# A change to a kernel

A Trainium2 kernel in raw Bass. Each change is traced through the code before it is run; then its result is given, and at the end why.

## The inputs

From the reference program:

~~~python
kernel_name = 'mk_decoder_preln_d1_seqx_r4_1f12a7'
~~~

The reference program's inputs, by name, type and shape:

~~~text
x: float32 [4, 1024, 256]
ctx_1024: float32 [4, 77, 256]
itok_BxS_1_4095: int32 [4, 1024]
L0_attn_in_proj_w: float32 [1024, 256]
L0_attn_conv_w: float32 [512, 1, 4]
L0_attn_x_proj_w: float32 [96, 512]
L0_attn_dt_proj_w: float32 [512, 64]
L0_attn_dt_proj_b: float32 [512]
L0_attn_A_log: float32 [512, 16]
L0_attn_D: float32 [512]
L0_attn_out_proj_w: float32 [256, 512]
L0_xattn_Wq: float32 [256, 256]
L0_xattn_bq: float32 [256]
L0_xattn_Wk: float32 [256, 256]
L0_xattn_bk: float32 [256]
L0_xattn_Wv: float32 [256, 256]
L0_xattn_bv: float32 [256]
L0_xattn_Wo: float32 [256, 256]
L0_xattn_bo: float32 [256]
L0_ffn_gate_w: float32 [8, 256]
L0_ffn_gate_up_w: float32 [8, 2048, 256]
L0_ffn_down_w: float32 [8, 256, 1024]
~~~

## The kernel

This version passes the check below. Parts that the changes do not touch are left out, as marked.

~~~python
import numpy as np
import concourse.bass as bass
from concourse import mybir
from collections import namedtuple
from contextlib import ExitStack
F32, BF16, I32, U32 = mybir.dt.float32, mybir.dt.bfloat16, mybir.dt.int32, mybir.dt.uint32
ACT = mybir.ActivationFunctionType
ALU = mybir.AluOpType
AXX = mybir.AxisListType.X
P = 128
BANK = 512
EPS = 1e-5
EXP_LIMIT = 30.0
EXP_LN = "natural_log_exp_and_others"
# ... lines 15 to 21 stand in the diff
        ("m_bxT", 6144), ("m_a_ring", 3072), ("m_delta1", 2048), ("m_uT1", 2048), ("m_c_bc", 8192),
        ("m_h_ring", 4096), ("m_xc", 2048), ("m_hc_ring", 4096), ("m_zT0", 2048), ("m_zT1", 2048), ("m_ygT", 2048),
        ("m_w_x", 512), ("m_w_dt", 512), ("m_xd_rows", 512), ("m_x_res", 1024), ("m_w_out", 1024), ("m_diag", 512),
        ("m_ident", 128), ("m_wconv", 16), ("m_negA", 64), ("m_dvec", 8), ("m_xd_bias", 8), ("m_stats", 24),
        ("m_mv", 8), ("m_rstd", 8), ("m_nmean", 8), ("m_tail", 16), ("m_tail_sum", 16), ("m_tail_tmp", 16),
        ("m_bT", 128), ("m_carry", 64),]
ATTENTION_MAP = {
    "m_w_in": [
# ... lines 30 to 39 left out
    "m_bxT": [
        ("t_xn", 1024), ("t_xnT", 1024), ("t_q", 1024), ("t_q_rot", 1024), ("t_rope_a", 512), ("t_rope_b", 512),
        ("t_xn2T", 1024),],
    "m_a_ring": [
# ... lines 44 to 51 left out
        ("t_xn2s", 2048),],
    "m_zT1": [
        ("t_xa2", 1024), ("t_xa3", 1024), ("t_xa4", 1024),],
    "m_w_x": [
# ... lines 56 to 67 stand in the diff
            at_name += width
    return found, at
# ... lines 70 to 77 stand in the diff
    R = dtproj_w.shape[0]
    KD = DM // P
    KE = ED // P
    CT = BANK
    TI = CT // P
    HALVES = T // CT
    NCH = NB * HALVES
    STEPS = N * KE
    TOTAL = NCH * STEPS
# ... lines 87 to 90 left out
    G = 4
    NG = N // G
    xv = x.rearrange("b (c i p) d -> (b c) p i d", p=P, i=TI)
    x1v = x1.rearrange("b (c i p) d -> (b c) p i d", p=P, i=TI)
# ... lines 95 to 104 stand in the diff
        w_dt = place("m_w_dt", [R + 1, ED])
        w_out = place("m_w_out", [P, KE, DM])
        wconv = place("m_wconv", [P, KE, KC])
        negA = place("m_negA", [P, KE, N])
        dvec = place("m_dvec", [P, KE])
# ... lines 110 to 129 left out
        bxT = place("m_bxT", [P, BXT, TI, ED])
        a_ring = place("m_a_ring", [P, A_RING, CT])
        h_ring = place("m_h_ring", [P, 2, KE, CT])
        hc_ring = place("m_hc_ring", [P, HC, 2, CT])
# ... lines 134 to 140 stand in the diff
        blank, blanked, diag_ready = sem("m_blank"), sem("m_blanked"), sem("m_diag_ready")
        negA_ready = sem("m_negA_ready")
        ln_step, log_done, rstd_ready, xn_ready = sem("m_ln_step"), sem("m_log_done"), sem("m_rstd_ready"), sem("m_xn_ready")
        xt_done, in_done, z_done = sem("m_xt_done"), sem("m_in_done"), sem("m_z_done")
# ... lines 145 to 169 left out
        def bank(kind, c, i=0):
            return ps[:, J + bank_of[kind][i], :]
# ... lines 172 to 175 left out
        def slots(body, attend):
            for h in range(-2, NCH + 1):
                for s in range(STEPS):
                    body(h, s, STEPS * h + s, 0 <= h + 1 < NCH, 0 <= h < NCH, h - 1 >= 0)
                    for g in ATTEND_AT.get((h - NCH, s), ()):
                        attend(g)
            for g in range(0, parts.last):
# ... lines 183 to 196 left out
        block = ctx.enter_context(nc.Block())
        @block.sync
        def _(sp):
            sp.dma_start(x_in[:], xv[0]).then_inc(x_loaded, 16)
            sp.dma_start(ident[:], ident_c).then_inc(w_in_loaded, 16)
            sp.dma_start(w_in[:], in_w.rearrange("(c p) e -> p c e", p=P)).then_inc(w_in_loaded, 16)
            xw = xproj_w.rearrange("(c p) f -> p c f", p=P)
            for dst, src in [(wconv[:], conv_w.rearrange("(c p) k -> p c k", p=P)),
# ... lines 205 to 207 left out
                             (w_dt[0:R, :], dtproj_w), (w_dt[R:R + 1, :], dtproj_b),
                             (negA[:], a_log.rearrange("(c p) n -> p c n", p=P)), (dvec[:], d_vec),
                             (w_out[:], out_w.rearrange("(c p) d -> p c d", p=P))]:
                sp.dma_start(dst, src).then_inc(consts, 16)
            def c_rows(h):
                return c_rows_dram[(h + 1) // HALVES, :, ((h + 1) % HALVES) * CT:((h + 1) % HALVES + 1) * CT]
            def load_c(h, g):
                if h >= 0:
                    sp.wait_ge(hc_done, (STEPS * h + (g + 1) * G * KE) // 2)
# ... lines 217 to 219 left out
            for h in range(-1, NCH + 1):
# ... lines 221 to 224 left out
                if h == NCH - 1:
# ... lines 226 to 228 left out
                    sp.wait_ge(a_ready, STEPS * (NCH - 1))
                    sp.wait_ge(bxT_ready, STEPS * (NCH - 1))
                    sp.wait_ge(x1_stored, 16 * 2)
                    parts.load_constants(sp)
# ... lines 233 to 251 left out
        def _(pool):
# ... lines 253 to 256 left out
            p.memset(xd_bias[ONE_ROW:ONE_ROW + 1, :], 1.0).then_inc(blanked, 1)
            pool.wait_ge(blanked, 1)
# ... lines 259 to 285 left out
            def slot(h, s, at, has_p, has_s, has_e):
# ... lines 287 to 292 left out
                if has_p:
                    if c == 0 and s == 0:
                        pool.wait_ge(consts, N_CONST)
# ... lines 296 to 313 left out
        def _(act):
# ... lines 315 to 326 left out
            def scale_u(k):
                c, n, i = k // STEPS, k % STEPS // KE, k % KE
                row = k // KE
# ... lines 330 to 333 left out
                if i == 0 and row >= BXT:
                    act.wait_ge(bx_done, KE * (row - BXT) + KE)
# ... lines 336 to 343 left out
            def slot(h, s, at, has_p, has_s, has_e):
# ... lines 345 to 354 left out
                if has_p:
# ... lines 356 to 359 left out
                    if c == 0 and s == XT_AT[1] + 1:
                        act.wait_ge(consts, N_CONST)
# ... lines 362 to 390 left out
                if has_p:
                    if s == XP_AT + KE:
                        if c == 0:
                            act.wait_ge(blanked, 1)
# ... lines 395 to 409 left out
                    for e in range(KE):
                        if s == UT_AT[e] + 1:
                            if e == 0 and c >= 2:
                                act.wait_ge(bxT_ready, STEPS * (c - 1))
# ... lines 414 to 418 left out
        def _(dve):
            v = nc.vector
            def scan(k):
                c, n, e = k // STEPS, k % STEPS // KE, k % KE
                row = k // KE
# ... lines 424 to 453 left out
            def slot(h, s, at, has_p, has_s, has_e):
# ... lines 455 to 471 left out
                if has_e and s in GATE_AT:
                    dve.wait_ge(y_done, STEPS * h)
                    dve.wait_ge(z_silu, h)
                    for i in (0, 1) if s == GATE_AT[0] else (2, 3):
                        z = zT[(h - 1) % 2][:, i, :]
                        v.tensor_tensor(z, ps[:, Y + i, :], z, ALU.mult).then_inc(gated, 1)
                if has_p:
                    if c == 0 and s == 0:
                        dve.wait_ge(consts, N_CONST)
# ... lines 481 to 489 left out
                    for e in range(KE):
                        if s == DT_AT[e] + 1:
                            dve.wait_ge(dt_done, KE * c + e + 1)
                            if c >= 2:
                                dve.wait_ge(a_ready, STEPS * (c - 1))
# ... lines 495 to 510 left out
        def _(pe):
# ... lines 512 to 520 left out
            def bx(k):
                row, e = k // KE, k % KE
                if e == 0:
                    pe.wait_ge(bxT_ready, TI * row + TI)
# ... lines 525 to 537 left out
            def d_term(c, e):
                if c == 0 and e == 0:
                    pe.wait_ge(diag_ready, KE)
                for i in range(TI):
                    last = t.matmul(ps[:, Y + i, e * P:(e + 1) * P], xc[:, e, i * P:(i + 1) * P], diag[:, e, :],
                                    start=False, stop=False, skip_group_check=True)
                last.then_inc(d_done, 1)
            def slot(h, s, at, has_p, has_s, has_e):
                c = h + 1
                if 0 <= at + 1 < TOTAL:
                    bx(at + 1)
                if has_s or (h == NCH and s < LAG):
                    base = STEPS * h
# ... lines 551 to 562 left out
                if has_p:
                    if c == 0 and s == XP_AT:
                        pe.wait_ge(consts, N_CONST)
# ... lines 566 to 628 left out
            turn = parts.pe_program(pe)
            def attend(g):
                if g == ATTEND_AT[0, 6][0]:
                    pe.wait_ge(scan_done, TOTAL)
                if g == -1:
                    pe.wait_ge(gated, TI * NCH)
                if g == 0:
                    for n in range(2):
# ... lines 637 to 643 stand in the diff
    NH, HD, E = 16, 16, gate_w.shape[1]
    HP = NH // 2
    KD = DM // P
    CH = BANK
    TI = CH // P
    NC = NBR * T // CH
# ... lines 650 to 652 left out
    UNITS = v_mask_c.shape[1]
# ... lines 654 to 663 left out
    NT = NC * TI
    HT = 2 * TI
    TOTAL = HT * NC
    HALVES = 2 * NC
    FIRST, LAST = -2 * HT, TOTAL + 2 * HT + 1
    P_RING, T_RING = 3, 3
    START, ANGLES = -HT, -HT - 3
    x1c = x1.rearrange("b (c i p) d -> (b c) p i d", p=P, i=TI)
    xn2c = xn2.rearrange("(c i p) d -> c p i d", i=TI, p=P)
    x2c = x2.rearrange("b (c i p) d -> (b c) p i d", p=P, i=TI)
    X_RING = 5
    xa = [place(f"t_xa{n}", [P, TI, DM]) for n in range(X_RING)]
    wq_sb, wk_sb, wv_sb, wo_sb = (place(f"t_{n}", [P, KD, DM]) for n in ("wq", "wk", "wv", "wo"))
    bq_bc, bv_bc, bo_bc = (place(f"t_{n}", [P, DM]) for n in ("bq", "bv", "bo"))
# ... lines 678 to 682 left out
    pos_i, pos_f = place("t_pos_i", [P, NC * TI], I32), place("t_pos_f", [P, NC * TI])
    ang, turns, sin_t, cos_t, tmp_t = (place(f"t_trig{i}", [P, NC * TI, HD // 2]) for i in range(5))
# ... lines 685 to 695 left out
    route, rec = place("t_route", [P, 3 * E + E * TI]), place("t_rec", [P, NT, 2, 2])
# ... lines 697 to 700 left out
    pos_f32, pos_u = place("t_pos_f32", [P, 2, TI]), place("t_pos_u", [P, 2, 2, TI], U32)
    steps = place("t_steps", [1, 2, STEPS])
    count_i, tiles_i, pairs_i = (place(f"t_{n}", [1, E], I32) for n in ("count_i", "tiles_i", "pairs_i"))
    tiles, pairs, pstart, pend, send, hop1, hop2, dp = (
        place(f"t_{n}", [1, E]) for n in ("tiles", "pairs", "pstart", "pend", "send", "hop1", "hop2", "dp"))
    full = place("t_full", [1, E + 1])
    passed, hops = place("t_passed", [1, STEPS, E]), place("t_hops", [1, STEPS, E])
    eid, first = place("t_eid", [1, STEPS]), place("t_first", [1, STEPS])
    S_BANK, J_BANK, O_BANK, T_BANK = 0, 4, 5, 6
    angle_consts, k_consts, consts = sem("t_angle_consts"), sem("t_k_consts"), sem("t_consts")
# ... lines 711 to 720 left out
    s_done, max_done, exp_done = sem("t_s_done"), sem("t_max_done"), sem("t_exp_done")
# ... lines 722 to 724 left out
    rk_done, rstep, placed, scattered = sem("t_rk_done"), sem("t_rstep"), sem("t_placed"), [sem("t_scattered0"), sem("t_scattered1")]
    blanked, zeroed, tabled = sem("t_blanked"), sem("t_zeroed"), sem("t_tabled")
# ... lines 727 to 730 left out
    jobs_at = [[("XT", 0, 1), ("XT", 1, 1)], [("Q", 0, 1)], [("Q", 1, 1), ("NT", 0, -2)], [("NT", 1, -2)],
               [("LG", 0, -2)], [("OUT", 0, -1)], [("OUT", 1, -1), ("QT", 0, 1)],
               [("QT", 1, 1), ("RK", 0, -2)]]
    def jobs(g):
        return [(kind, g // HT + ahead, i) for kind, i, ahead in jobs_at[g % HT] if 0 <= g // HT + ahead < NC]
    nth = {job: n for n, job in enumerate(job for g in range(FIRST, LAST) for job in jobs(g))}
# ... lines 737 to 747 left out
    def scores_of(g):
        two = ps[:, S_BANK + 2 * (g % 2):S_BANK + 2 * (g % 2) + 2, 0:HM]
        return two.rearrange("p a (h m) -> p a h m", m=M)
    job_bank = ps[:, J_BANK, :]
    def load_x(sp, c):
        if c:
            sp.wait_ge(x_loaded, 16 * c)
        sp.dma_start(xa[c % X_RING][:], x1c[c]).then_inc(x_loaded, 16)
    def load_constants(sp):
        load_x(sp, 0)
        for loaded, pairs in (
                (angle_consts, [(pos_i[:], pos), (inv_freq[:], inv_freq_c)]),
                (k_consts, [(ctx_rep[:, c, :, r * M:(r + 1) * M],
                             ctx_t[c * P:(c + 1) * P, :].rearrange("p (b m) -> p b m", m=M))
                            for c in range(KD) for r in range(REP)] +
                 [(wk_sb[:], wk.rearrange("(c p) e -> p c e", p=P)), (bk_col[:], bk), (mask[:], head_mask_c)]),
                (consts, [(wv_sb[:], wv.rearrange("(c p) e -> p c e", p=P)),
                          (bv_bc[:], bv.unsqueeze(0).to_broadcast([P, DM])), (v_mask[:], v_mask_c),
                          (wq_sb[:], wq.rearrange("(c p) e -> p c e", p=P)),
                          (bq_bc[:], bq.unsqueeze(0).to_broadcast([P, DM])),
                          (wo_sb[:], wo.rearrange("(c p) e -> p c e", p=P)),
                          (gw_sb[:], gate_w.rearrange("(c p) e -> p c e", p=P)),
                          (bo_bc[:], bo.unsqueeze(0).to_broadcast([P, DM])),
# ... lines 771 to 773 left out
        sp.dma_start(slots.rearrange("(p j) d -> p (j d)", p=P), blank_c).then_inc(blanked, 16)
        load_x(sp, 1)
    def keep_chunks(sp):
        for c in range(2, X_RING):
            load_x(sp, c)
        sp.wait_ge(zeroed, 1)
# ... lines 780 to 785 stand in the diff
            if c:
                sp.wait_ge(xn2_kept, 16 * c)
            sp.dma_start(xn2c[c], xn2s[:, c % 2, :, :]).then_inc(xn2_kept, 16)
# ... lines 789 to 799 stand in the diff
            for u in range(UNITS):
                pool.wait_ge(v_evac, (b * UNITS + u) // 2 + 1)
                v = v_all[:, b, u, :].rearrange("p (a h d) -> p a h d", a=2, d=HD)
# ... lines 803 to 828 left out
        def scatter(c):
            pool.wait_ge(placed, c + 1)
            if c == 0:
                pool.wait_ge(blanked, 16 * 3)
            for k in range(2):
                for i in range(TI):
                    nc.gpsimd.indirect_dma_start(
                        out=slots, out_offset=bass.IndirectOffsetOnAxis(ap=pos_u[:, c % 2, k, i:i + 1], axis=0),
                        in_=rec[:, c * TI + i, k, :], in_offset=None).then_inc(scattered[c % 2], 16)
        def slot(g):
            c, q = g // HT, g % HT
            if g == START:
                nc.gpsimd.memset(zero_rows[:], 0.0).then_inc(zeroed, 1)
                pool.wait_ge(consts, N_CONST)
            if g == -2:
                mask_values(0)
            if 0 <= g - 1 < TOTAL:
                normalise(g - 1)
            if 0 <= c + 1 < NC and q in (3, 4, 5):
                for k in (2 * (q - 3), 2 * (q - 3) + 1):
                    rope(c + 1, k)
            if 0 <= c < NC and q == 1:
                pool.wait_ge(xn_ready, TI * c + TI)
                tt(xa[c % X_RING][:], xa[c % X_RING][:], bo_bc[:].unsqueeze(1).to_broadcast([P, TI, DM]),
# ... lines 853 to 855 left out
            if q == 0 and 0 <= c - 3 < NC:
                scatter(c - 3)
        return slot
    def act_program(act):
# ... lines 860 to 875 left out
        def turned(h, u):
# ... lines 877 to 880 left out
            a.activation(pT[0:n, k % T_RING, :], ps[0:n, T_BANK + k % 2, :], ACT.Copy).then_inc(tr_evac, 1)
        def head_out(h):
# ... lines 883 to 885 left out
            a.activation(oT[:, h // 2 % 2, h % 2, :], ps[:, O_BANK, :], ACT.Copy).then_inc(o_evac, 1)
        def keys_and_angles():
            act.wait_ge(k_consts, N_K)
            for c in range(KD):
                act.wait_ge(k_done, c + 1)
                a.activation(kT[:, c, :], ps[:, O_BANK, 0:NBR * M], ACT.Identity,
# ... lines 892 to 897 left out
        def slot(g):
# ... lines 899 to 907 left out
            for kind, k, i in jobs(g):
# ... lines 909 to 913 left out
                if kind == "QT":
                    act.wait_ge(qt_done, KD * k + i + 1)
                    if k >= 2:
                        act.wait_ge(s_done, HT * (k - 2) + HT)
# ... lines 918 to 931 left out
    def dve_program(dve):
# ... lines 933 to 962 left out
        def measure(c, i, st, chain):
            v.bn_stats(st[:, i, :], xa[c % X_RING][:, i, :]).then_inc(chain, 1)
# ... lines 965 to 982 left out
        def maxima(g):
            dve.wait_ge(s_done, g + 1)
# ... lines 985 to 1025 left out
        def place(c):
            dve.wait_ge(rk_done, c + 1)
            v.tensor_tensor(base[:, c % 2, :], job_bank[:, E * TI:E * TI + E],
                            base[:, (c + 1) % 2, :] if c else index_cap, ALU.add)
            then(v.tensor_tensor(where[:], job_bank[:, 0:E * TI].rearrange("p (e i) -> p e i", e=E),
                                 over_i(base[:, (c + 1) % 2, :] if c else index_cap), ALU.add))
            then(v.tensor_tensor(at[:], one[:], where[:].unsqueeze(1).to_broadcast([P, 2, E, TI]), ALU.mult))
            v.sem_inc(emptied, 1)
            then(v.reduce_sum(pos_f32[:], at[:].rearrange("p k e i -> p k i e"), AXX))
            if c >= 2:
                dve.wait_ge(scattered[c % 2], 16 * 2 * TI * (c // 2))
            v.tensor_copy(pos_u[:, c % 2, :, :], pos_f32[:]).then_inc(placed, 1)
        def list_steps():
            last = base[0:1, (NC + 1) % 2, :]
# ... lines 1040 to 1044 left out
            then(v.tensor_copy(tiles[:], tiles_i[:]))
# ... lines 1046 to 1049 left out
            then(v.tensor_scalar(pstart[:], pstart[:], float(PAIRS), None, ALU.min))
            then(v.tensor_scalar(pend[:], pend[:], float(PAIRS), None, ALU.min))
            then(v.memset(full[:, E:E + 1], 0.0))
            then(v.tensor_tensor(full[:, 0:E], pend[:], pstart[:], ALU.subtract))
            then(v.scalar_tensor_tensor(out=tiles[:], in0=full[:, 0:E], scalar=-2.0, in1=tiles[:],
                                        op0=ALU.mult, op1=ALU.add))
            then(v.tensor_tensor_scan(send[:], ones, tiles[:], 0.0, ALU.mult, ALU.add))
            then(v.tensor_scalar(hop1[:], full[:, 0:E], -2.0 * P, float(CAP), ALU.mult, ALU.add))
            then(v.tensor_scalar(hop2[:], tiles[:], -float(P), float(CAP), ALU.mult, ALU.add))
            then(v.tensor_tensor(dp[:], full[:, 1:E + 1], full[:, 0:E], ALU.subtract))
            then(v.scalar_tensor_tensor(out=hop2[:], in0=dp[:], scalar=2.0 * P, in1=hop2[:], op0=ALU.mult, op1=ALU.add))
            for lo, n, ends, hop in ((0, PAIRS, pend, hop1), (PAIRS, SINGLES, send, hop2)):
                wide = [1, n, E]
                then(v.tensor_tensor(passed[:, lo:lo + n, :], steps[:, 0, lo:lo + n].unsqueeze(2).to_broadcast(wide),
                                     ends[:].unsqueeze(1).to_broadcast(wide), ALU.is_ge))
                then(v.tensor_tensor(hops[:, lo:lo + n, :], passed[:, lo:lo + n, :],
                                     hop[:].unsqueeze(1).to_broadcast(wide), ALU.mult))
            then(v.reduce_sum(eid[:], passed[:], AXX))
            then(v.reduce_sum(first[:], hops[:], AXX))
            then(v.tensor_tensor(first[:], first[:], steps[:, 1, :], ALU.add))
# ... lines 1070 to 1077 stand in the diff
            if g == ANGLES:
                angles()
            if g == START:
                dve.wait_ge(consts, N_CONST)
            if g == START + 1:
                key_blocks()
            if 0 <= g - 1 < TOTAL:
                recip(g - 1)
            if 0 <= g + 1 < TOTAL:
                maxima(g + 1)
            for kind, k, i in jobs(g):
# ... lines 1089 to 1094 left out
                if kind == "OUT":
                    dve.wait_ge(out_done, 2 * k + i + 1)
                    dve.wait_ge(bo_added, k + 1)
                    x = xa[k % X_RING][:, 2 * i:2 * i + 2, :]
# ... lines 1099 to 1106 left out
            if q == 7 and 0 <= c - 1 < NC:
# ... lines 1108 to 1111 left out
            if q in (4, 5) and 0 <= c - 2 < NC:
                choose(c - 2, q - 4)
            if q == 7 and 0 <= c - 2 < NC:
                share_out(c - 2)
                place(c - 2)
            if q == 1 and 0 <= c - 2 < NC:
# ... lines 1118 to 1121 left out
            if 0 <= c + 2 < NC:
# ... lines 1123 to 1136 left out
    def pe_program(pe):
        t = nc.tensor
        def keys():
            pe.wait_ge(k_consts, N_K)
            for c in range(KD):
                if c:
                    pe.wait_ge(k_evac, c)
                for n in range(KD):
                    last = t.matmul(ps[:, O_BANK, 0:NBR * M], wk_sb[:, n, c * P:(c + 1) * P], ctx_rep[:, n, :, 0:M],
                                    start=(n == 0), stop=(n == KD - 1))
                last.then_inc(k_done, 1)
        def values(f):
            if f == 0:
                pe.wait_ge(k_evac, KD)
                pe.wait_ge(consts, N_CONST)
            else:
                pe.wait_ge(v_evac, f)
            for i in range(2):
                b, u = (2 * f + i) // UNITS, (2 * f + i) % UNITS
                for n in range(KD):
                    last = t.matmul(ps[:, O_BANK, i * DM:(i + 1) * DM],
# ... lines 1158 to 1160 left out
        def turned(src, done):
            for i in range(TI):
                last = t.transpose(job_bank[:, i * P:(i + 1) * P], src(i), ident[:])
# ... lines 1164 to 1171 left out
        def job(kind, c, i):
# ... lines 1173 to 1186 left out
            if kind == "NT":
                pe.wait_ge(xn2_ready, TI * c + TI)
                turned(lambda j: xn2s[:, c % 2, j, i * P:(i + 1) * P], nt_done)
            if kind == "LG":
                wait_emptied(pe, "NT", c, 1)
# ... lines 1192 to 1204 left out
        def scores(g):
# ... lines 1206 to 1210 left out
            for n in range(2):
                last = t.matmul(ps[:, S_BANK + 2 * (g % 2) + n, 0:HM], qT[:, c % 2, hf, i * P:(i + 1) * P],
                                k_blk[:, hf, c // CB, n * HM:(n + 1) * HM], start=True, stop=True)
            last.then_inc(s_done, 1)
        def turn(h, u):
# ... lines 1216 to 1220 left out
            for i in range(TI):
                last = t.transpose(ps[0:n, T_BANK + k % 2, i * P:(i + 1) * P],
                                   probs[:, h % P_RING, i, u * P:u * P + n], ident[:])
            last.then_inc(tr_done, 1)
        def times_v(h, u):
# ... lines 1226 to 1234 left out
            t.matmul(ps[:, O_BANK, :], v_all[0:n, b, u, h % 2 * P:(h % 2 + 1) * P], pT[0:n, k % T_RING, :],
                     start=(u == 0), stop=(u == UNITS - 1)).then_inc(pv_done, 1)
        def slot(g):
            if g == -1:
                pe.wait_ge(k_blocks, KD * HP)
            if 0 <= g + 1 < TOTAL:
# ... lines 1241 to 1244 left out
            ahead = 1 if g < TOTAL else 0
# ... lines 1246 to 1252 left out
                keys()
            for f in range(V_FILLS):
                if g == VALUES_AT[f]:
# ... lines 1256 to 1300 stand in the diff
        y_done, y_ready, added = sem("e_y_done"), sem("e_y_ready"), sem("e_added")
        def gu_bank(s, g, which):
# ... lines 1303 to 1349 stand in the diff
                        out=out, out_offset=bass.IndirectOffsetOnAxis(ap=who[:, tile:tile + 1], axis=0),
                        in_=y[:, s % 2, i, :], in_offset=None, compute_op=ALU.add).then_inc(added, 16)
            for s in range(X_RING - 1):
                gather(s)
            for s in range(STEPS):
                if s + X_RING - 1 < STEPS:
                    gather(s + X_RING - 1)
                scatter(s)
# ... lines 1358 to 1364 stand in the diff
                                     ACT.Copy).then_inc(xT_ready, 1)
            def gelu(s, g):
                k = first_group[s] + g
                act.wait_ge(gu_done, k + 1)
                if k >= 2:
                    act.wait_ge(h_ready, k - 1)
                nc.scalar.activation(gact[:, k % 2, :], gu_bank(s, g, 0), ACT.Gelu).then_inc(g_ready, 1)
            turn_x(0)
            for s in range(STEPS):
                gelu(s, 0)
                if s + 1 < STEPS:
# ... lines 1376 to 1379 left out
        def _(dve):
            def times_up(s, g):
                k = first_group[s] + g
# ... lines 1383 to 1385 left out
                n = chunks_of[s]
                nc.vector.tensor_tensor(h_out(s, g), gact[:, k % 2, :].rearrange("p (f t) -> p f t", f=n),
                                        gu_bank(s, g, 1).rearrange("p (f t) -> p f t", f=n),
                                        ALU.mult).then_inc(h_ready, 1)
# ... lines 1390 to 1397 stand in the diff
            for s in range(STEPS):
                times_up(s, 0)
                if s:
                    weigh(s - 1)
                for g in range(1, groups_of[s]):
                    times_up(s, g)
            weigh(STEPS - 1)
# ... lines 1405 to 1413 stand in the diff
                for c in range(KD):
                    for i in range(n):
                        last = t.transpose(ps[:, X_BANK, (c * n + i) * P:(c * n + i + 1) * P],
                                           xg[:, s % X_RING, i, c * P:(c + 1) * P], ident[:])
# ... lines 1418 to 1424 stand in the diff
                    for which in range(2):
# ... lines 1426 to 1432 stand in the diff
                e = pe.value_load(tables[0:1, 0, s:s + 1], min_val=0, max_val=E - 1)
                pe.wait_ge(w2_loaded, pe.value_load(tables[0:1, 2, s:s + 1], min_val=16, max_val=16 * E))
# ... lines 1435 to 1441 stand in the diff
                                        start=(f == 0), stop=(f == KF - 1))
                last.then_inc(y_done, 1)
            turn_x(0)
            for s in range(STEPS):
                pe.wait_ge(w1_loaded[s % W1_RING], 16 * KD * (s // W1_RING + 1))
# ... lines 1447 to 1450 left out
                if s + 1 < STEPS:
# ... lines 1452 to 1454 left out
            down(STEPS - 1)
def decoder_layer(nc, a, out):
    NB, T, DM = a["x"].shape
    N = a["a_log"].shape[1]
    NTOK = NB * T
    E, F2 = a["gate_up_w"].shape[0], a["gate_up_w"].shape[2]
    NT = NTOK // P
    c_rows = nc.dram_tensor("c_rows", (NB, N, T), F32).ap()
    x1 = nc.dram_tensor("x1", (NB, T, DM), F32).ap()
# ... lines 1464 to 1478 stand in the diff
    i = {k: np.asarray(v) for k, v in inputs.items()}
    B, T, D = i["x"].shape
    ED, _, KC = i["L0_attn_conv_w"].shape
    N = i["L0_attn_A_log"].shape[1]
    E = i["L0_ffn_gate_w"].shape[0]
    HD = 16
    NTOK = B * T
    NT = NTOK // P
# ... lines 1487 to 1489 left out
    M = i["ctx_1024"].shape[1]
    G = -(-(P // HD) * M // P)
    v_rows = (np.arange(G) * P + np.arange(P)[:, None]) // M
    arrays = dict(
        x=i["x"], in_w=i["L0_attn_in_proj_w"].T, conv_w=i["L0_attn_conv_w"][:, 0, :], xproj_w=i["L0_attn_x_proj_w"].T,
        dtproj_w=i["L0_attn_dt_proj_w"].T, dtproj_b=i["L0_attn_dt_proj_b"].reshape(1, ED),
        a_log=i["L0_attn_A_log"], d_vec=i["L0_attn_D"].reshape(ED // P, P).T, out_w=i["L0_attn_out_proj_w"].T,
        ident=np.eye(P, dtype=f32),
        ctx_t=i["ctx_1024"].reshape(-1, D).T, pos=i["itok_BxS_1_4095"].reshape(NT, P).T,
        wq=i["L0_xattn_Wq"].T, wk=i["L0_xattn_Wk"].T, wv=i["L0_xattn_Wv"].T, wo=i["L0_xattn_Wo"].T,
        bq=i["L0_xattn_bq"], bk=i["L0_xattn_bk"].reshape(D // P, P).T, bv=i["L0_xattn_bv"], bo=i["L0_xattn_bo"],
# ... lines 1501 to 1505 left out
        rec=np.stack([np.arange(NTOK).reshape(NT, P).T.repeat(2, 1).reshape(P, NT, 2), np.zeros((P, NT, 2))], 3).astype(f32),
        blank=np.stack([NTOK + np.arange(NSLOTS) % P, np.zeros(NSLOTS)], 1).astype(f32).reshape(P, -1),
        steps=np.stack([np.append(np.arange(PAIRS), np.arange(SINGLES)),
                        np.append(2 * P * np.arange(PAIRS), P * np.arange(SINGLES))]).astype(f32)[None],
        gate_up_w=i["L0_ffn_gate_up_w"].transpose(0, 2, 1), down_w=i["L0_ffn_down_w"].transpose(0, 2, 1),
    )
    arrays = {k: np.ascontiguousarray(v) for k, v in arrays.items()}
    nc = bacc.Bacc("TRN2", target_bir_lowering=False, num_devices=1)
    aps = {k: nc.dram_tensor(f"in_{k}", v.shape, mybir.dt.from_np(v.dtype), kind="ExternalInput").ap()
           for k, v in arrays.items()}
    out = nc.dram_tensor("out_0", (NTOK + P, D), F32, kind="ExternalOutput").ap()
    decoder_layer(nc, aps, out)
    r = run_bass_kernel_spmd(nc, [{f"in_{k}": v for k, v in arrays.items()}], core_ids=[0])
    return r.results[0]["out_0"][0:NTOK].reshape(B, T, D)
~~~

## The check

Each version is built for the chip and then run in the instruction-level simulator with its race detector on. The run must end, and the outputs must be finite and agree with the reference within bounds. A version can fail by a data race, a semaphore race, a deadlock, NaN or inf, wrong values, a read of memory that it has not written, or a refusal by the build. The simulator fills memory that was never written with NaN and refuses most reads of bytes that still belong to an earlier tile.

## Change 1, to the kernel above

~~~diff
--- before.py
+++ after.py
@@ -15,7 +15,8 @@
 SILU = "silu_and_others"
 PAIRS, SINGLES = 31, 9
 STEPS = PAIRS + SINGLES
-W1_RING = 6
+W1_RING, W1_AHEAD = 6, 2
+M_RING, M_AHEAD = 8, 4
 NSLOTS = 8 * 4096 + 2 * P * 40
 STATE_MAP = [
         ("m_w_in", 2048), ("m_x_in", 1024), ("m_xnT", 1024), ("m_u", 2048), ("m_delta0", 2048), ("m_uT0", 2048),
@@ -56,12 +57,23 @@
         ("t_rank_w", 256), ("t_zero_rows", 256), ("t_steps", 80), ("t_passed", 320), ("t_hops", 320), ("t_eid", 40),
         ("t_first", 40),],
 }
+EXPERTS_MAP = {
+    "m_w_in": [
+        ("e_w1_2", 4096), ("e_w1_3", 4096), ("e_xg", 2048),],
+    "m_bxT": [
+        ("e_w1_0", 4096), ("e_xT", 1024), ("e_gact", 1024),],
+    "m_a_ring": [
+        ("e_w1_1", 4096), ("e_w2", 16384), ("e_w1_4", 4096), ("e_w1_5", 4096), ("e_hT", 4096), ("e_y", 1024),
+        ("e_meta", 144), ("e_who", 72),],
+    "m_ident": [
+        ("e_ident", 128),],
+}
 def offsets():
     found, at = {}, 0
     for name, width in STATE_MAP:
         found[name] = at
         at += width
-    for under, names in ATTENTION_MAP.items():
+    for under, names in [*ATTENTION_MAP.items(), *EXPERTS_MAP.items()]:
         at_name = found[under]
         for name, width in names:
             found[name] = at_name
@@ -70,8 +82,9 @@
 MAP, ARENA = offsets()
 ATTEND_AT = {(-1, 60): range(-16, -9), (0, 0): (-9,), (0, 6): (-8,), (0, 21): (-7,), (0, 22): (-6,), (0, 23): (-5,),
              (0, 24): (-4,), (0, 51): (-3,), (0, 53): (-2,), (0, 55): (-1,)}
+Weights = namedtuple("Weights", "w1 w2 meta w1_loaded w2_loaded meta_loaded load_w1 load_w2 load_meta")
 Parts = namedtuple("Parts", "load_constants keep_chunks pool_program act_program dve_program pe_program first last")
-def mamba_phase(nc, x, in_w, conv_w, xproj_w, dtproj_w, dtproj_b, a_log, d_vec, out_w, ident_c, c_rows_dram, x1, attention):
+def mamba_phase(nc, place, x, in_w, conv_w, xproj_w, dtproj_w, dtproj_b, a_log, d_vec, out_w, ident_c, c_rows_dram, x1, attention):
     NB, T, DM = x.shape
     ED, KC = conv_w.shape
     N = a_log.shape[1]
@@ -95,10 +108,6 @@
     with ExitStack() as ctx:
         def sem(name):
             return ctx.enter_context(nc.semaphore(name))
-        start = -(-nc.sbuf_base // 32) * 32
-        ctx.enter_context(nc.sbuf_tensor("arena", [P, ARENA], F32))
-        def place(name, shape, dt=F32):
-            return nc.alloc_sbuf_tensor_at(name, shape, dt, offset=start + 4 * MAP[name])
         ident = place("m_ident", [P, P])
         w_in = place("m_w_in", [P, KD, 2 * ED])
         w_x = place("m_w_x", [P, KE, P])
@@ -134,7 +143,7 @@
         carry = place("m_carry", [P, N, KE])
         c_bc = place("m_c_bc", [P, N, CT])
         ps = ctx.enter_context(nc.psum_tensor("m_ps", [P, 8, BANK], F32))
-        parts = attention(place, sem, ident, ps)
+        parts = attention(sem, ident, ps)
         Y, BX, J = 0, 4, 6
         x_loaded, w_in_loaded, consts = sem("m_x_loaded"), sem("m_w_in_loaded"), sem("m_consts")
         res_loaded, x1_stored = sem("m_res_loaded"), sem("m_x1_stored")
@@ -637,7 +646,7 @@
                         pe.wait_ge(emptied[n], fills[n])
                 turn(g)
             slots(slot, attend)
-def attention_parts(nc, place, sem, ident, ps, x1, ctx_t, pos, wq, wk, wv, wo, bq, bk, bv, bo, head_mask_c, v_mask_c,
+def attention_parts(nc, place, weights, sem, ident, ps, x1, ctx_t, pos, wq, wk, wv, wo, bq, bk, bv, bo, head_mask_c, v_mask_c,
                     inv_freq_c, gate_w, rank_c, route_c, rec_c, blank_c, steps_c, x2, xn2, spare, slots, tables):
     NBR, T, DM = x1.shape
     M = ctx_t.shape[1] // NBR
@@ -780,6 +789,9 @@
         for rows in spare:
             sp.dma_start(rows, zero_rows[:]).then_inc(blanked, 16)
         for c in range(NC):
+            if c == NC - 1:
+                sp.wait_ge(s_done, TOTAL)
+                weights.load_w2(sp, 0)
             wait_emptied(sp, "OUT", c, 1)
             sp.dma_start(x2c[c], xa[c % X_RING][:]).then_inc(x2_stored, 16)
             sp.wait_ge(xn2_ready, TI * c + TI)
@@ -789,11 +801,16 @@
             if c + X_RING < NC:
                 sp.wait_ge(x2_stored, 16 * (c + 1))
                 load_x(sp, c + X_RING)
+        sp.wait_ge(tabled, 3)
+        for r in range(W1_AHEAD):
+            weights.load_w1(sp, r)
+        sp.wait_ge(blanked, 16 * 3)
+        for n in range(2):
+            sp.wait_ge(scattered[n], 16 * NT)
+        for r in range(M_AHEAD):
+            weights.load_meta(sp, r)
         sp.wait_ge(x2_stored, 16 * NC)
         sp.wait_ge(xn2_kept, 16 * NC)
-        for n in range(2):
-            sp.wait_ge(scattered[n], 16 * NT)
-        sp.wait_ge(blanked, 16 * 3)
     def pool_program(pool):
         tt = nc.gpsimd.tensor_tensor
         def mask_values(b):
@@ -1070,8 +1087,8 @@
             then(v.tensor_scalar(full[:, 0:1], full[:, 0:1], 2.0 * P, None, ALU.mult))
             then(v.tensor_scalar(first[:, PAIRS:STEPS], first[:, PAIRS:STEPS], full[:, 0:1], None, ALU.add))
             then(v.tensor_scalar(eid[:], eid[:], float(E - 1), None, ALU.min))
-            v.tensor_copy(tables[:, 0, :], eid[:])
-            v.tensor_copy(tables[:, 1, :], first[:])
+            v.tensor_copy(tables[:, 0, :], eid[:]).then_inc(tabled, 1)
+            v.tensor_copy(tables[:, 1, :], first[:]).then_inc(tabled, 1)
             v.tensor_scalar(tables[:, 2, :], eid[:], 16.0, 16.0, ALU.mult, ALU.add).then_inc(tabled, 1)
         def slot(g):
             c, q = g // HT, g % HT
@@ -1256,45 +1273,58 @@
                     values(f)
         return slot
     return Parts(load_constants, keep_chunks, pool_program, act_program, dve_program, pe_program, FIRST, LAST)
-def load_w1(sp, s, tables, gate_up_w, w1, w1_loaded):
-    E, D = gate_up_w.shape[0], gate_up_w.shape[1]
-    e = sp.value_load(tables[0:1, 0, s:s + 1], min_val=0, max_val=E - 1)
-    for c in range(D // P):
-        sp.dma_start(w1[:, s % W1_RING, c, :],
-                     gate_up_w[bass.ds(e, 1), c * P:(c + 1) * P, :].rearrange("a p f -> (a p) f")).then_inc(w1_loaded[s % W1_RING], 16)
-def experts_phase(nc, xn2, slots, tables, gate_up_w, down_w, ident_c, out):
+def tiles_of(s):
+    return (2 * s, 2 * s + 1) if s < PAIRS else (PAIRS + s,)
+def expert_weights(place, sem, tables, slots, gate_up_w, down_w):
     E, D, F2 = gate_up_w.shape
-    F = F2 // 2
-    KD, KF = D // P, F // P
-    X_RING, M_RING, M_AHEAD = 4, 8, 4
+    KD, KF = D // P, F2 // 2 // P
     NSLOT = slots.shape[0]
-    tiles_of = [(2 * k, 2 * k + 1) for k in range(PAIRS)] + [(2 * PAIRS + k,) for k in range(SINGLES)]
-    TILES = tiles_of[-1][-1] + 1
-    chunks_of = [KF // 4 if len(tiles) == 2 else KF // 2 for tiles in tiles_of]
+    w1 = [place(f"e_w1_{n}", [P, KD, F2]) for n in range(W1_RING)]
+    w2 = place("e_w2", [P, E, KF, D])
+    meta = place("e_meta", [P, 2 * PAIRS + SINGLES, 2])
+    w1_loaded = [sem(f"e_w1_loaded{i}") for i in range(W1_RING)]
+    w2_loaded = sem("e_w2_loaded")
+    meta_loaded = [sem(f"e_meta_loaded{i}") for i in range(M_RING)]
+    def load_w1(sp, s):
+        e = sp.value_load(tables[0:1, 0, s:s + 1], min_val=0, max_val=E - 1)
+        for c in range(KD):
+            sp.dma_start(w1[s % W1_RING][:, c, :], gate_up_w[bass.ds(e, 1), c * P:(c + 1) * P, :].rearrange(
+                "a p f -> (a p) f")).then_inc(w1_loaded[s % W1_RING], 16)
+    def load_w2(sp, e):
+        if e:
+            sp.wait_ge(w2_loaded, 16 * e)
+        sp.dma_start(w2[:, e, :, :], down_w[e].rearrange("(c p) d -> p c d", p=P)).then_inc(w2_loaded, 16)
+    def load_meta(sp, s):
+        row = sp.value_load(tables[0:1, 1, s:s + 1], min_val=0, max_val=NSLOT - 2 * P)
+        n, lo = len(tiles_of(s)), tiles_of(s)[0]
+        sp.dma_start(meta[:, lo:lo + n, :], slots[bass.ds(row, n * P), :].rearrange("(i p) d -> p i d", p=P)) \
+            .then_inc(meta_loaded[s % M_RING], 16)
+    return Weights(w1, w2, meta, w1_loaded, w2_loaded, meta_loaded, load_w1, load_w2, load_meta)
+def experts_phase(nc, place, weights, xn2, tables, out):
+    w1, w2, meta = weights.w1, weights.w2, weights.meta
+    w1_loaded, w2_loaded, meta_loaded = weights.w1_loaded, weights.w2_loaded, weights.meta_loaded
+    _, E, KF, D = w2.shape
+    F = KF * P
+    KD = D // P
+    X_RING = 4
+    TILES = 2 * PAIRS + SINGLES
+    chunks_of = [KF // 4 if len(tiles_of(s)) == 2 else KF // 2 for s in range(STEPS)]
     groups_of = [KF // n for n in chunks_of]
     first_group = [sum(groups_of[:s]) for s in range(STEPS + 1)]
-    loads_of = [sum(len(tiles_of[r]) for r in range(s % X_RING, s + 1, X_RING)) for s in range(STEPS)]
+    loads_of = [sum(len(tiles_of(r)) for r in range(s % X_RING, s + 1, X_RING)) for s in range(STEPS)]
     with ExitStack() as ctx:
-        def sb(name, shape, dt=F32):
-            return ctx.enter_context(nc.sbuf_tensor(name, shape, dt))
         def sem(name):
             return ctx.enter_context(nc.semaphore(name))
-        w1 = sb("e_w1", [P, W1_RING, KD, F2])
-        w2 = sb("e_w2", [P, E, KF, D])
-        meta = sb("e_meta", [P, TILES, 2])
-        who = sb("e_who", [P, TILES], U32)
-        ident = sb("e_ident", [P, P])
-        xg = sb("e_xg", [P, X_RING, 2, D])
-        xT = sb("e_xT", [P, 2, KD, 2 * P])
-        gact = sb("e_gact", [P, 2, BANK])
-        hT = sb("e_hT", [P, 2, KF, 2 * P])
-        y = sb("e_y", [P, 2, 2, D])
+        who = place("e_who", [P, TILES], U32)
+        ident = place("e_ident", [P, P])
+        xg = place("e_xg", [P, X_RING, 2, D])
+        xT = place("e_xT", [P, 2, KD, 2 * P])
+        gact = place("e_gact", [P, 2, BANK])
+        hT = place("e_hT", [P, 2, KF, 2 * P])
+        y = place("e_y", [P, 2, 2, D])
         ps = ctx.enter_context(nc.psum_tensor("e_ps", [P, 8, BANK], F32))
         Y_BANK, X_BANK = 4, 6
-        consts = sem("e_consts")
-        w1_loaded = [sem(f"e_w1_loaded{i}") for i in range(W1_RING)]
-        w2_loaded, who_ready = sem("e_w2_loaded"), sem("e_who_ready")
-        meta_loaded = [sem(f"e_meta_loaded{i}") for i in range(M_RING)]
+        who_ready = sem("e_who_ready")
         x_loaded = [sem(f"e_x_loaded{i}") for i in range(X_RING)]
         x_turned, xT_ready = sem("e_x_turned"), sem("e_xT_ready")
         gu_done, g_ready, h_ready = sem("e_gu_done"), sem("e_g_ready"), sem("e_h_ready")
@@ -1303,47 +1333,36 @@
             return ps[:, 2 * ((first_group[s] + g) % 2) + which, :]
         def h_out(s, g):
             n = chunks_of[s]
-            return hT[:, s % 2, g * n:(g + 1) * n, 0:len(tiles_of[s]) * P]
+            return hT[:, s % 2, g * n:(g + 1) * n, 0:len(tiles_of(s)) * P]
         block = ctx.enter_context(nc.Block())
         @block.sync
         def _(sp):
-            def load_meta(s):
-                row = sp.value_load(tables[0:1, 1, s:s + 1], min_val=0, max_val=NSLOT - 2 * P)
-                n = len(tiles_of[s])
-                lo = tiles_of[s][0]
-                sp.dma_start(meta[:, lo:lo + n, :], slots[bass.ds(row, n * P), :].rearrange("(i p) d -> p i d", p=P)) \
-                    .then_inc(meta_loaded[s % M_RING], 16)
             for s in range(STEPS):
-                if s >= W1_RING:
-                    sp.wait_ge(gu_done, first_group[s - W1_RING + 1])
-                load_w1(sp, s, tables, gate_up_w, w1, w1_loaded)
-                if s == 0:
-                    for r in range(M_AHEAD):
-                        load_meta(r)
-                if s < E:
-                    if s:
-                        sp.wait_ge(w2_loaded, 16 * s)
-                    sp.dma_start(w2[:, s, :, :], down_w[s].rearrange("(c p) d -> p c d", p=P)).then_inc(w2_loaded, 16)
+                if s >= W1_AHEAD:
+                    if s >= W1_RING:
+                        sp.wait_ge(gu_done, first_group[s - W1_RING + 1])
+                    weights.load_w1(sp, s)
+                if 0 < s < E:
+                    weights.load_w2(sp, s)
                 if s + M_AHEAD < STEPS:
-                    load_meta(s + M_AHEAD)
+                    weights.load_meta(sp, s + M_AHEAD)
             sp.wait_ge(added, 16 * TILES)
         @block.gpsimd
         def _(pool):
-            nc.gpsimd.dma_start(ident[:], ident_c).then_inc(consts, 16)
             def gather(s):
                 if s >= X_RING:
                     pool.wait_ge(x_turned, s - X_RING + 1)
                 pool.wait_ge(meta_loaded[s % M_RING], 16 * (s // M_RING + 1))
-                lo, n = tiles_of[s][0], len(tiles_of[s])
+                lo, n = tiles_of(s)[0], len(tiles_of(s))
                 nc.gpsimd.tensor_copy(who[:, lo:lo + n], meta[:, lo:lo + n, 0]).then_inc(who_ready, 1)
                 pool.wait_ge(who_ready, s + 1)
-                for i, tile in enumerate(tiles_of[s]):
+                for i, tile in enumerate(tiles_of(s)):
                     nc.gpsimd.indirect_dma_start(
                         out=xg[:, s % X_RING, i, :], out_offset=None, in_=xn2,
                         in_offset=bass.IndirectOffsetOnAxis(ap=who[:, tile:tile + 1], axis=0)).then_inc(x_loaded[s % X_RING], 16)
             def scatter(s):
                 pool.wait_ge(y_ready, s + 1)
-                for i, tile in enumerate(tiles_of[s]):
+                for i, tile in enumerate(tiles_of(s)):
                     if tile:
                         pool.wait_ge(added, 16 * tile)
                     nc.gpsimd.indirect_dma_start(
@@ -1358,7 +1377,7 @@
         @block.scalar
         def _(act):
             def turn_x(s):
-                n = len(tiles_of[s]) * P
+                n = len(tiles_of(s)) * P
                 act.wait_ge(x_turned, s + 1)
                 nc.scalar.activation(xT[:, s % 2, :, 0:n],
                                      ps[:, X_BANK, 0:KD * n].rearrange("p (c t) -> p c t", c=KD),
@@ -1390,8 +1409,8 @@
             def weigh(s):
                 dve.wait_ge(y_done, s + 1)
                 if s >= 2:
-                    dve.wait_ge(added, 16 * (tiles_of[s - 2][-1] + 1))
-                for i, tile in enumerate(tiles_of[s]):
+                    dve.wait_ge(added, 16 * (tiles_of(s - 2)[-1] + 1))
+                for i, tile in enumerate(tiles_of(s)):
                     last = nc.vector.tensor_scalar(y[:, s % 2, i, :], ps[:, Y_BANK + s % 2, i * D:(i + 1) * D],
                                                    meta[:, tile, 1:2], None, ALU.mult)
                 last.then_inc(y_ready, 1)
@@ -1405,9 +1424,8 @@
         @block.tensor
         def _(pe):
             t = nc.tensor
-            pe.wait_ge(consts, 16)
             def turn_x(s):
-                n = len(tiles_of[s])
+                n = len(tiles_of(s))
                 pe.wait_ge(x_loaded[s % X_RING], 16 * loads_of[s])
                 if s:
                     pe.wait_ge(xT_ready, s)
@@ -1418,7 +1436,7 @@
                 last.then_inc(x_turned, 1)
             def gate_up(s, g):
                 k = first_group[s] + g
-                n, wide = chunks_of[s], len(tiles_of[s]) * P
+                n, wide = chunks_of[s], len(tiles_of(s)) * P
                 if k >= 2:
                     pe.wait_ge(h_ready, k - 1)
                 for f in range(n):
@@ -1426,7 +1444,7 @@
                         lo = which * F + (g * n + f) * P
                         for c in range(KD):
                             last = t.matmul(gu_bank(s, g, which)[:, f * wide:(f + 1) * wide],
-                                            w1[:, s % W1_RING, c, lo:lo + P],
+                                            w1[s % W1_RING][:, c, lo:lo + P],
                                             xT[:, s % 2, c, 0:wide], start=(c == 0), stop=(c == KD - 1))
                 last.then_inc(gu_done, 1)
             def down(s):
@@ -1435,7 +1453,7 @@
                 pe.wait_ge(h_ready, first_group[s + 1])
                 if s >= 2:
                     pe.wait_ge(y_ready, s - 1)
-                for i in range(len(tiles_of[s])):
+                for i in range(len(tiles_of(s))):
                     for f in range(KF):
                         last = t.matmul(ps[:, Y_BANK + s % 2, i * D:(i + 1) * D], hT[:, s % 2, f, i * P:(i + 1) * P],
                                         w2[:, bass.ds(e, 1), f, :].rearrange("p a n -> p (a n)"),
@@ -1464,15 +1482,23 @@
     xn2 = nc.dram_tensor("xn2", (NTOK + P, DM), F32).ap()
     slots = nc.dram_tensor("slots", (NSLOTS, 2), F32).ap()
     x2 = out[0:NTOK, :].rearrange("(b t) d -> b t d", b=NB)
-    with nc.sbuf_tensor("tables", [1, 3, STEPS], I32) as tables:
-        def attention(place, sem, ident, ps):
-            return attention_parts(nc, place, sem, ident, ps, x1, a["ctx_t"], a["pos"], a["wq"], a["wk"], a["wv"], a["wo"],
+    with ExitStack() as ctx:
+        tables = ctx.enter_context(nc.sbuf_tensor("tables", [1, 3, STEPS], I32))
+        start = -(-nc.sbuf_base // 32) * 32
+        ctx.enter_context(nc.sbuf_tensor("arena", [P, ARENA], F32))
+        def place(name, shape, dt=F32):
+            return nc.alloc_sbuf_tensor_at(name, shape, dt, offset=start + 4 * MAP[name])
+        def sem(name):
+            return ctx.enter_context(nc.semaphore(name))
+        weights = expert_weights(place, sem, tables, slots, a["gate_up_w"], a["down_w"])
+        def attention(sem, ident, ps):
+            return attention_parts(nc, place, weights, sem, ident, ps, x1, a["ctx_t"], a["pos"], a["wq"], a["wk"], a["wv"], a["wo"],
                                    a["bq"], a["bk"], a["bv"], a["bo"], a["head_mask"], a["v_mask"], a["inv_freq"],
                                    a["gate_w"], a["rank_w"], a["route"], a["rec"], a["blank"], a["steps"], x2,
                                    xn2[0:NTOK, :], (xn2[NTOK:NTOK + P, :], out[NTOK:NTOK + P, :]), slots, tables)
-        mamba_phase(nc, a["x"], a["in_w"], a["conv_w"], a["xproj_w"], a["dtproj_w"], a["dtproj_b"], a["a_log"],
+        mamba_phase(nc, place, a["x"], a["in_w"], a["conv_w"], a["xproj_w"], a["dtproj_w"], a["dtproj_b"], a["a_log"],
                     a["d_vec"], a["out_w"], a["ident"], c_rows, x1, attention)
-        experts_phase(nc, xn2, slots, tables, a["gate_up_w"], a["down_w"], a["ident"], out)
+        experts_phase(nc, place, weights, xn2, tables, out)
 def kernel(**inputs):
     import concourse.bacc as bacc
     from concourse.bass_utils import run_bass_kernel_spmd
~~~

### Trace

1. The diff in order.
- Constants: `W1_AHEAD` 2, and `M_RING, M_AHEAD` 8 and 4 become global.
- `EXPERTS_MAP` puts the `e_` buffers on the arena, and `offsets()` walks it too.
- `mamba_phase` takes `place` and `attention_parts` takes `weights`.
- `keep_chunks` gains `load_w2(sp, 0)`, two `load_w1` and four `load_meta`, and its final waits move.
- `tabled` gets three increments.
- `expert_weights` owns 15 semaphores, `w1`, `w2` and `meta`.
- `experts_phase` loses the identity load and `consts`, and starts its loads later.
- `tiles_of` becomes a function, and `w1` becomes six tensors.
- `decoder_layer` holds the arena around both phases.

2. Map arithmetic, in fp32 columns. The STATE_MAP offsets are `m_w_in` 0, `m_bxT` 10240, `m_a_ring` 16384, `m_zT1` 44032, `m_w_x` 48128, `m_x_res` 49664, `m_diag` 51712 and `m_ident` 52224. The end is 52736, or 210944 bytes.
   - `tables` was already held under the arena, at 480 bytes per partition plus alignment, so the peak does not grow in the first phase. The usable size is about 208 KiB, and 210944 + 480 + at most 31 bytes of rounding is 211455 above the base. The second phase now uses that same arena.

3. Do expert buffers overlap each other?
   - Under `m_w_in`: `w1_2` 0–4096, `w1_3` to 8192, `xg` to 10240, which is exactly where `m_bxT` begins.
   - Under `m_bxT`: `w1_0` 10240–14336, `xT` to 15360, `gact` to 16384.
   - Under `m_a_ring`: `w1_1` to 20480, `w2` to 36864, `w1_4` to 40960, `w1_5` to 45056, `hT` to 49152, `y` to 50176, `meta` to 50320, `who` to 50392.
   - Shapes with D 256, F2 2048, E 8: `w1` 2·2048 = 4096; `w2` 8·8·256 = 16384; `xg` 4·2·256 = 2048; `xT` 2·2·256 = 1024; `hT` 2·8·256 = 4096; `meta` 71·2 = 142 of 144; `who` 71 of 72. All fit and none overlap.

4. Which early writes land on live attention data? Four kinds run before the phase ends: `w2[0]`, `w1_0`, `w1_1` and `meta`.
   - `w1_0` covers 10240–14336, which is `t_xn`, `t_xnT`, `t_q` and `t_q_rot` exactly. Their last users are XT, Q, rope and QT of the last chunk. SP waits `tabled` 3. Those increments follow `place(NC - 1)`, which waits `rk_done`, and that sits behind LG, NT, OUT, the values product and the scores of that chunk. The chain covers PE, ACT and Pool. `t_rope_a` and `t_xn2T` begin at 14336 and 15360, outside the write.

5. `w1_1` covers 16384–20480 and `w2[0]` covers 20480–22528. The attention names there are in left-out lines. The wait before `w2[0]`, `sp.wait_ge(s_done, TOTAL)`, ends the reads of `qT` and `k_blk`, as operands of `scores` alone among the printed PE reads. Whether exactly those names lie in 20480–22528 is not printed. Nothing printed contradicts it.
   - Could `t_rec` or `t_xn2s`, still read by DMA after `tabled`, lie under `w1_1`? `t_xn2s` closes the last group before `m_zT1`, so it is not the first name of `m_a_ring`. For `t_rec` the lines are left out. This stays open.

6. `meta` covers 50176–50320, inside the old `m_x_res`. The `m_w_x` attention group sums 256+256+80+320+320+40+40 = 1312, so it ends at 49440, below `meta`. The mamba reads of `x_res` precede x1 stores, and attention consumes all of x1 before `tabled`. This place is free.

7. Do the early loads read finished data? `load_w1` reads `tables[0]` and `load_meta` reads `tables[1]`. All three DVE writes now increment `tabled`, so 3 means all have completed. `load_meta` reads `slots`, after `blanked` 48 and both `scattered` at 16·NT. With NC 8, each parity scatters 4 chunks × 8 DMAs = 32 = NT. That is the full count, which the Trainium skill's DMA page requires before data counts as landed.

8. Can the new waits deadlock? At c = 7 SP waits `s_done` TOTAL. By then it has stored x2 and xn2 for chunks 0 to 6 and issued `load_x` up to chunk 7 (at c = 2). The scores of the last chunk need neither the last x2 store nor xn2 keep. `tabled` needs DVE alone past `rk_done`; DVE's wait for an xn2 slot concerns chunk 5, already kept. Scatter waits `blanked`, which SP issued at the start. No cycle closes.

9. Semaphore counts in the experts loop. `w2_loaded`: 16 early, then s = 1..7 each waits 16·s and adds 16, ending at 128, the `max_val` 16·E. `w1_loaded[0]` and `[1]` have 32 early each (two slices), and PE waits `16 * KD` = 32.
   - Step s = 2 is the first load in the phase and s = 6 waits `gu_done` ≥ `first_group[1]` before reusing ring 0. Last trip s = 39: `gu_done` ≥ `first_group[34]`.
   - `meta`: 0–3 early, s = 0 loads 4, s = 4 loads 8 on semaphore 0 after `w2_loaded` 64. As previously, that wait covers `w2[3]`, issued after meta 0. The order of issue for these pairs is kept; the Trainium skill does say DMAs through one engine may complete out of order, but this relation is no weaker than it was.

10. Removed identity load. `e_ident` has offset 52224, the bytes of `m_ident`, loaded by SP in the first phase and used by every transpose. No EXPERTS_MAP or attention entry seen covers it. It is a fresh name never written through itself, but `alloc_sbuf_tensor_at` fixes an address, and the other overlaid names also share bytes that way. The bytes are written. The phase boundary orders PE's reads after that load, already consumed by PE.

11. Removed final waits? `x2_stored`, `xn2_kept`, `scattered` and `blanked` all still stand before the block ends. So `hT` over `t_xa3`/`t_xa4` and the `added` DMAs on `out` follow the stores. In-flight `w1`, `w2` and `meta` loads cross the boundary, but their consumers wait the same outer semaphores, and these are not released with the mamba stack. Fifteen more live semaphores stay plausible under the 256 on the core, of which some are reserved; the full count is not printed.

12. Weighing. Printed lines close the table reads, the slot reads, deadlock, counts and space. The riskiest new access is the early DMA into 16384–22528, guarded by `sp.wait_ge(s_done, TOTAL)` and `sp.wait_ge(tabled, 3)`. If a name there outlives its guard, a data race comes first. The printed overlays are cut to match their guards exactly, so a pass is forecast.

Verdict before the run: it passes the check (chance of passing: 73 in 100).

### Result

The version read memory that it had not written, or went out of bounds.

~~~text
RuntimeError: Attempt to read data for sbuf tensor e_ident_17599 (id: 138) accessed memory that's potentially conflicting with
  - m_ident_57 (line 1490, 
~~~

## Trying a fix

The message refuses a read through `e_ident_17599` (id 138), whose bytes still belong to `m_ident_57`; it is cut after "line 1490". `EXPERTS_MAP` gives `e_ident` the offset of `m_ident`, 52224. SP writes the identity once, through `m_ident`. The change removed the second phase's DMA into `ident` and left `ident = place("e_ident", [P, P])`, so the transposes of `turn_x` read a tensor that no instruction writes. Step 10 took written bytes for enough; the other overlaid names are each written through themselves before a read. The repair must let PE read through the handle that was written. Sharing one `m_ident` handle does this; a new load would also serve, but would restore the removed DMA and its semaphore. No other printed expert buffer is read unwritten.

~~~diff
--- before.py
+++ after.py
@@ -66,6 +66,4 @@
         ("e_w1_1", 4096), ("e_w2", 16384), ("e_w1_4", 4096), ("e_w1_5", 4096), ("e_hT", 4096), ("e_y", 1024),
         ("e_meta", 144), ("e_who", 72),],
-    "m_ident": [
-        ("e_ident", 128),],
 }
 def offsets():
@@ -85,5 +83,5 @@
 Weights = namedtuple("Weights", "w1 w2 meta w1_loaded w2_loaded meta_loaded load_w1 load_w2 load_meta")
 Parts = namedtuple("Parts", "load_constants keep_chunks pool_program act_program dve_program pe_program first last")
-def mamba_phase(nc, place, x, in_w, conv_w, xproj_w, dtproj_w, dtproj_b, a_log, d_vec, out_w, ident_c, c_rows_dram, x1, attention):
+def mamba_phase(nc, place, ident, x, in_w, conv_w, xproj_w, dtproj_w, dtproj_b, a_log, d_vec, out_w, ident_c, c_rows_dram, x1, attention):
     NB, T, DM = x.shape
     ED, KC = conv_w.shape
@@ -109,5 +107,4 @@
         def sem(name):
             return ctx.enter_context(nc.semaphore(name))
-        ident = place("m_ident", [P, P])
         w_in = place("m_w_in", [P, KD, 2 * ED])
         w_x = place("m_w_x", [P, KE, P])
@@ -1301,5 +1298,5 @@
             .then_inc(meta_loaded[s % M_RING], 16)
     return Weights(w1, w2, meta, w1_loaded, w2_loaded, meta_loaded, load_w1, load_w2, load_meta)
-def experts_phase(nc, place, weights, xn2, tables, out):
+def experts_phase(nc, place, weights, ident, xn2, tables, out):
     w1, w2, meta = weights.w1, weights.w2, weights.meta
     w1_loaded, w2_loaded, meta_loaded = weights.w1_loaded, weights.w2_loaded, weights.meta_loaded
@@ -1317,5 +1314,4 @@
             return ctx.enter_context(nc.semaphore(name))
         who = place("e_who", [P, TILES], U32)
-        ident = place("e_ident", [P, P])
         xg = place("e_xg", [P, X_RING, 2, D])
         xT = place("e_xT", [P, 2, KD, 2 * P])
@@ -1497,7 +1493,8 @@
                                    a["gate_w"], a["rank_w"], a["route"], a["rec"], a["blank"], a["steps"], x2,
                                    xn2[0:NTOK, :], (xn2[NTOK:NTOK + P, :], out[NTOK:NTOK + P, :]), slots, tables)
-        mamba_phase(nc, place, a["x"], a["in_w"], a["conv_w"], a["xproj_w"], a["dtproj_w"], a["dtproj_b"], a["a_log"],
+        ident = place("m_ident", [P, P])
+        mamba_phase(nc, place, ident, a["x"], a["in_w"], a["conv_w"], a["xproj_w"], a["dtproj_w"], a["dtproj_b"], a["a_log"],
                     a["d_vec"], a["out_w"], a["ident"], c_rows, x1, attention)
-        experts_phase(nc, place, weights, xn2, tables, out)
+        experts_phase(nc, place, weights, ident, xn2, tables, out)
 def kernel(**inputs):
     import concourse.bacc as bacc
~~~

Both phases now name the same tensor, written by the first phase's DMA and never overwritten: expert buffers end at 50392, below 52224. The shared handle adds no bytes, DMA or semaphore, and no count moves. What remains is a fault the refusal may have hidden, chiefly in the early writes to 16384–22528, whose attention names are partly left out. The run reached the second phase's transposes, which makes a race in the early loads less likely, so a pass is expected. Chance of passing: 86 in 100.

The patched version passed the check.

The run confirms that one shared handle ends the refusal, and it shows no second fault; the patched version was not run on a chip. Only the check falls quiet: the identity's address, contents and reads stay as they were in the failing version. Nothing is given up, and the load stays removed. The forecast's "never overwritten" rests partly on left-out attention names.

## Why change 1 failed

The rule that decides the case stands in the check's statement: most reads of bytes that still belong to an earlier tile are refused, so the right contents are not enough. Before the change, `e_ident` had its own load, and `pe.wait_ge(consts, 16)` held PE for it. By the code, a chip would read the identity matrix of the first phase, and no printed overlay covers those columns. The failing version on a chip: not run.

The trace in hindsight. Step 10 went wrong. It noted "It is a fresh name never written through itself" and then closed the point with "The bytes are written", as if the simulator tracked addresses only.

Its comparison, "the other overlaid names also share bytes that way", is true of the addresses but does not support the point. `w1`, `w2` and `meta` are filled by DMA, `xg` by the gather, and `who`, `xT`, `gact`, `hT` and `y` by compute, each under its own `e_` name before any read. Step 12 then ranked the early DMA as the riskiest new access and left this read out. Its ground, that the printed overlays match their guards exactly, goes beyond step 5, which had left the names under 16384–22528 open.

Step 8 is wrong that "`tabled` needs DVE alone past `rk_done`". After that wait, `place(7)` still waits `scattered[1]` for 16 · 2 · `TI` · 3 = 384, the scatters of chunks 1, 3 and 5, which Pool issues. For these `scatter` waits only for `placed` of those chunks and for `blanked`, and Pool's earlier waits are for work that stands ahead of `place(7)`, so no cycle closes. The offsets, sizes and counts in steps 2, 3, 6 and 7 recount correctly.

To carry over. When a change deletes a load and lays a new tensor name over bytes that another name filled, look for a write through the new name before its first read. For most reads, the right contents at the same address do not satisfy this checker.
